# A change to a kernel

A Trainium2 kernel in raw Bass. Each change is traced through the code before it is run; then its result is given, and at the end why.

## The inputs

From the reference program:

~~~python
kernel_name = 'mk_xattn_ffn_d2_seqx_r4_8c0225'
~~~

The reference program's inputs, by name, type and shape:

~~~text
x: float32 [8, 256, 512]
ctx_512: float32 [8, 256, 128]
L0_xattn_Wq: float32 [512, 512]
L0_xattn_Wkv_expand: float32 [1024, 128]
L0_xattn_Wout: float32 [512, 512]
L0_ffn_W1: float32 [2048, 512]
L0_ffn_W2: float32 [512, 2048]
L1_xattn_Wq: float32 [2048, 512]
L1_xattn_w_kc_q: float32 [16, 128, 384]
L1_xattn_w_kc_kv: float32 [16, 128, 128]
L1_xattn_W_qr: float32 [16, 384, 64]
L1_xattn_W_kr: float32 [16, 128, 64]
L1_xattn_Wo: float32 [512, 2048]
L1_ffn_router_w: float32 [8, 512]
L1_ffn_down_w: float32 [8, 16, 512]
L1_ffn_up_w: float32 [8, 512, 16]
~~~

## The kernel

This version passes the check below. Parts that the changes do not touch are left out, as marked.

~~~python
from contextlib import ExitStack
import concourse.bass as bass
from concourse import mybir
F32 = mybir.dt.float32
F32R = mybir.dt.float32r
BF16 = mybir.dt.bfloat16
U32 = mybir.dt.uint32
ALU = mybir.AluOpType
ACT = mybir.ActivationFunctionType
AX = mybir.AxisListType
P = 128
B, S, D = 8, 256, 512
TPB = S // P
TILES = B * TPB
DC = D // P
CTX = 128
DMA = 16
EPS = 1e-5
H0, HD0 = 16, 32
GROUPS = H0 // 4
F = 2048
FC = F // P
MAGIC = 1.5 * 2.0 ** 23
H1, R1 = 16, 64
PAIRS = H1 // 2
E, EI = 8, 16
def products(pe, out, pairs, start=True, stop=True):
    last = None
# ... lines 29 to 31 left out
        last = pe.matmul(out, lh, rh, start=False, stop=stop and n == len(pairs) - 1)
# ... lines 33 to 35 left out
class Memory:
    def __init__(self, nc, phase):
        self.nc, self.phase, self.stack = nc, phase, ExitStack()
    def __enter__(self):
        self.stack.__enter__()
        return self
    def __exit__(self, *a):
        return self.stack.__exit__(*a)
    def sb(self, name, shape, dt=F32):
        return self.stack.enter_context(self.nc.sbuf_tensor(f"{self.phase}_{name}", shape, dt))
    def ps(self, name, shape, dt=F32):
        return self.stack.enter_context(self.nc.psum_tensor(f"{self.phase}_{name}", shape, dt))
    def sem(self, name):
# ... lines 49 to 54 stand in the diff
    return dve.bn_aggr(mean_var, stats)
def inverse_deviations(nc, phase, mv, rstd):
    with Memory(nc, phase) as m:
        var = m.sb("var", [P, TILES])
        dev = m.sb("dev", [P, TILES])
        sq = m.sb("sq", [P, TILES])
        var_ready, dev_ready = m.sem("var_ready"), m.sem("dev_ready")
        with m.block() as block:
            @block.vector
            def _(dve):
                dve.tensor_scalar(var[:, :], mv[:, :, 1], EPS, None, ALU.add).then_inc(var_ready, 1)
                dve.wait_ge(dev_ready, 1)
                dve.reciprocal(rstd[:, :], dev[:, :])
                dve.drain()
                dve.tensor_tensor(sq[:, :], rstd[:, :], rstd[:, :], ALU.mult)
                dve.drain()
                dve.tensor_tensor(sq[:, :], sq[:, :], var[:, :], ALU.mult)
                dve.drain()
                dve.tensor_scalar(sq[:, :], sq[:, :], -0.5, 1.5, ALU.mult, ALU.add)
                dve.drain()
                dve.tensor_tensor(rstd[:, :], rstd[:, :], sq[:, :], ALU.mult)
            @block.scalar
            def _(act):
                act.wait_ge(var_ready, 1)
                act.activation(dev[:, :], var[:, :], ACT.Sqrt).then_inc(dev_ready, 1)
# ... lines 80 to 92 left out
class Numbering:
    def __init__(self):
        full = [x for slot in slots_of() for x in slot if x[0] != "T"]
        first = [x for slot in slots_of(is_first=True) for x in slot if x[0] != "T"]
        self.per = len(full)
        self.per_hi = sum(kind_of(x) in SPLIT0 for x in full)
        self.at0 = len(BEGIN0) - (self.per - len(first))
        self.hi0 = sum(kind_of(x) in SPLIT0 for x in BEGIN0) - (
            self.per_hi - sum(kind_of(x) in SPLIT0 for x in first))
    def begin(self, b, slots, skipped=0, skipped_hi=0):
# ... lines 103 to 105 left out
            n, hi = len(BEGIN0), sum(kind_of(x) in SPLIT0 for x in BEGIN0)
        for slot in slots:
            for x in slot:
                if x[0] == "T":
                    continue
                out[x] = (b * self.per + n, b * self.per_hi + hi, n % 2 if self.per % 2 == 0 else None)
# ... lines 112 to 122 stand in the diff
            identf, maskf = ident, w.sb("maskf", [P, P])
            stats = w.sb("stats", [P, TILES, 6])
            raws = [raw[:, 0:2048].rearrange("p (c n) -> p c n", c=DC), raw[:, 2048:3072],
                    raw[:, 3072:5120].rearrange("p (c n) -> p c n", c=DC)]
            x_in, w_in, c_in = w.sem("x_in"), [w.sem(f"w_in{i}") for i in range(3)], w.sem("c_in")
            split_hi = w.sem("split_hi")
            XG = 4
            with w.block() as block:
                @block.sync
                def _(sp):
                    sp.dma_start(raws[0], io["wq0"].rearrange("(c p) n -> p c n", p=P)).then_inc(w_in[0], DMA)
                    sp.dma_start(raws[1], io["wkv0"]).then_inc(w_in[1], DMA)
                    sp.dma_start(raws[2], io["wo0"].rearrange("(c p) n -> p c n", p=P)).then_inc(w_in[2], DMA)
                    sp.dma_start(identf[:, :], io["ident"]).then_inc(c_in, DMA)
                    sp.dma_start(maskf[:, :], io["mask"]).then_inc(c_in, DMA)
                @block.gpsimd
                def _(pool):
                    pool.wait_ge(c_in, 2 * DMA)
                    pool.tensor_copy(identb[:, :], identf[:, :])
                    pool.tensor_copy(maskb[:, :], maskf[:, :])
                @block.scalar
                def _(act):
                    for g in range(TILES // XG):
                        act.dma_start(X[:, XG * g:XG * g + XG, :],
                                      io["x"].rearrange("(t p) d -> p t d", p=P)[:, XG * g:XG * g + XG, :]
                                      ).then_inc(x_in, DMA)
                    for i, hi in enumerate((wq_h, wkv_h, wo_h)):
                        act.wait_ge(w_in[i], DMA)
                        act.activation(hi[:], raws[i], ACT.Copy).then_inc(split_hi, 1)
                @block.vector
                def _(dve):
                    for i, (hi, lo) in enumerate(((wq_h, wq_l), (wkv_h, wkv_l), (wo_h, wo_l))):
                        dve.wait_ge(split_hi, i + 1)
                        dve.tensor_tensor(lo[:], raws[i], f32(hi[:]), ALU.subtract)
                    dve.wait_ge(x_in, TILES // XG * DMA)
                    for t in range(TILES):
                        dve.bn_stats(stats[:, t, :], X[:, t, :])
                    dve.drain()
# ... lines 161 to 173 stand in the diff
        probs = [m.sb(f"probs{i}", [P, 4 * 3 * P]) for i in range(2)]
        pT = m.sb("pT", [P, 4, 3 * P])
        c_h, c_l = m.sb("c_h", [P, 4, S], F32R), m.sb("c_l", [P, 4, S], F32R)
        stats, new_mv = m.sb("stats", [P, TPB, 6]), m.sb("new_mv", [P, TPB, 2])
        s_q0, s_q1 = m.ps("s_q0", [P, 4, P]), m.ps("s_q1", [P, 4, S])
        t_k0, t_k1 = m.ps("t_k0", [P, 4, S]), m.ps("t_k1", [P, 4, P])
        work = [m.ps(f"work{i}", [P, D]) for i in range(2)]
        ctx_in, ctx_hi, ctx_split = m.sem("ctx_in"), m.sem("ctx_hi"), m.sem("ctx_split")
        y_ready, v_ready, v_moved = m.sem("y_ready"), m.sem("v_ready"), m.sem("v_moved")
        worked, work_hi, work_free = m.sem("worked"), m.sem("work_hi"), m.sem("work_free")
        stacked = [m.sem(f"stacked{j}") for j in range(4)]
        scored, maxed, exped, normed = m.sem("scored"), m.sem("maxed"), m.sem("exped"), m.sem("normed")
        turned, evac_act, evac_dve = m.sem("turned"), m.sem("evac_act"), m.sem("evac_dve")
        SCALE = float(HD0) ** -0.5
# ... lines 188 to 191 left out
        L = B - 1
        count = lambda slots: (sum(x[0] != "T" for s in slots for x in s),
                               sum(kind_of(x) in SPLIT0 for s in slots for x in s))
        short = tuple(a - c for a, c in zip(count(slots_of()), count(slots_of(turns=False))))
        def all_batches(eng, begin, slots, end):
# ... lines 197 to 202 left out
            at = numbers.begin(L, last, *short)
# ... lines 204 to 206 left out
        with m.block() as block:
            @block.sync
            def _(sp):
# ... lines 210 to 213 left out
                def stack(b, n_proj3, is_begin=False):
                    sp.wait_ge(work_free, n_proj3 + 1)
                    for j in range(4):
                        if not is_begin:
                            sp.wait_ge(scored, (b * 4 + j) * 2 + 2)
                        src = slice(32 * j, 32 * j + 32)
                        for r, (q, k) in enumerate(((qk_h, qk_h), (qk_l, qk_h), (qk_h, qk_l))):
                            dst = slice(32 * r, 32 * r + 32)
# ... lines 222 to 234 left out
            def _(pe):
# ... lines 236 to 264 left out
                def piece(step, n, bank, slot, nb, ready):
# ... lines 266 to 273 left out
                    elif kind == "proj":
# ... lines 275 to 277 left out
                        cols = slice(i * P, (i + 1) * P)
# ... lines 279 to 309 left out
                def slots(b, steps, at):
                    for i, slot_steps in enumerate(steps):
                        scores(b, i)
                        for x in slot_steps:
# ... lines 314 to 327 left out
                            piece(x, at[x][0], at[x][2], slot, nb, ready)
                def end(at):
                    transpose_probs(B * 4 - 1, 3)
                    for x in at:
                        piece(x, at[x][0], at[x][2], B * 4 - 1, B, at["pv3'"][0] + 1)
# ... lines 333 to 338 stand in the diff
                        act.wait_ge(worked, n_v1 + 1)
                    act.activation(cT_h[:, :], ctx_raw[:, :], ACT.Copy).then_inc(ctx_hi, 1)
                def exponentials(slot, i, part):
                    act.wait_ge(maxed, 2 * slot + part + 1)
                    if part == 0 and (not isinstance(slot, int) or slot >= 2):
                        act.wait_ge(turned, 2 * slot - 2)
                    src, width = ((s_q0, P), (s_q1, S))[part]
                    for h in range(4):
                        at = part * 4 * P + h * width
                        m_at = part * 4 + h
                        last = act.activation(probs[i % 2][:, at:at + width], src[:, h, :], ACT.Exp,
                                              bias=neg_max[:, m_at:m_at + 1], scale=SCALE,
                                              accum_out=sums[:, m_at:m_at + 1])
                    last.then_inc(exped, 1)
                def copy_probs(slot):
                    act.wait_ge(turned, 2 * slot + 1)
                    act.activation(pT[:, :, 0:S], t_k0[:, :, :], ACT.Copy).then_inc(evac_act, 1)
# ... lines 356 to 400 left out
            def _(dve):
# ... lines 402 to 431 left out
                def piece(step, n, n_hi, bank, nb):
                    kind, i, out = kind_of(step), int(step.strip("'")[-1]), work[bank]
                    if kind in SPLIT0:
                        dve.wait_ge(work_hi, n_hi + 1)
                        if kind == "lnt":
                            hi = yT_h[:, :, i * P:(i + 1) * P]
                            lo, src = yT_l[:, :, i * P:(i + 1) * P], out[:, :].rearrange("p (c t) -> p c t", c=DC)
                        elif kind == "proj":
                            hi, lo = qk_h[:, :, i, :], qk_l[:, :, i, :]
                            src = out[:, :].rearrange("p (a t) -> p a t", a=2)
                        else:
                            hi, lo, src = c_h[:, i, :], c_l[:, i, :], out[:, 0:S]
# ... lines 444 to 451 left out
                    else:
                        tile = nb * TPB + i
                        xt = X[:, bass.ds(tile, 1), :].rearrange("p a d -> p (a d)")
# ... lines 455 to 470 left out
                def slots(b, steps, at):
                    for i, slot_steps in enumerate(steps):
# ... lines 473 to 483 left out
                        if i == 2 and "lnt0" in at:
                            normalise_y(b + 2)
                        if i == 3 and "lnt0" in at:
                            split_context(b + 2)
                def end(at):
                    copy_probs(B * 4 - 1)
# ... lines 490 to 708 stand in the diff
                        n = g * DC + c
                        if n >= 2:
                            pe.wait_ge(split_lo, n - 1)
                        for i in range(HB):
                            h = g * HB + i
                            last = pe.matmul(banks[2 + n % 2][:, i * R1:(i + 1) * R1], wq[:, h, c * P:(c + 1) * P],
                                             mid[:, h, :], start=True, stop=True)
                        last.then_inc(made, 1)
            @block.scalar
            def _(act):
                for g in range(2):
                    act.wait_ge(made, g + 1)
                    act.activation(mid[:, g * HB:(g + 1) * HB, :], banks[g][:, :].rearrange("p (h r) -> p h r", h=HB),
                                   ACT.Copy).then_inc(moved, 1)
                for n in range(2 * DC):
                    act.wait_ge(made, n + 3)
                    act.activation(A_h[:, n % DC, n // DC * D:(n // DC + 1) * D], banks[2 + n % 2][:, :], ACT.Copy
                                   ).then_inc(split_hi, 1)
            @block.vector
            def _(dve):
                for n in range(2 * DC):
                    cols = slice(n // DC * D, (n // DC + 1) * D)
# ... lines 731 to 759 stand in the diff
                    act.activation(VO_h[:, h, :], banks[h % 4][:, :], ACT.Copy).then_inc(split_hi, 1)
            @block.vector
            def _(dve):
                dve.wait_ge(kr_hi, 1)
                dve.tensor_tensor(kr_l[:, :], kr[:, :], f32(kr_h[:, :]), ALU.subtract)
                for h in range(H1):
# ... lines 766 to 778 stand in the diff
        ctx_sum = m.sb("ctx_sum", [P, 2, S])
        kv_h = [m.sb(f"kv_h{i}", [P, 2, S], F32R) for i in range(2)]
        kv_l = [m.sb(f"kv_l{i}", [P, 2, S], F32R) for i in range(2)]
        y = m.sb("y", [P, TPB, D])
        yT_h, yT_l = m.sb("yT_h", [P, DC, S], F32R), m.sb("yT_l", [P, DC, S], F32R)
        qk_h, qk_l = m.sb("qk_h", [P, 2 * S], F32R), m.sb("qk_l", [P, 2 * S], F32R)
        neg_max, sums, inv = m.sb("neg_max", [P, 4]), m.sb("sums", [P, 4]), m.sb("inv", [P, 4])
# ... lines 786 to 793 left out
        table_in, ctx_in, kv_ready = m.sem("table_in"), m.sem("ctx_in"), m.sem("kv_ready")
        y_ready = m.sem("y_ready")
        a_made, a_hi, a_free = m.sem("a_made"), m.sem("a_hi"), m.sem("a_free")
        b_made, b_hi, b_free = m.sem("b_made"), m.sem("b_hi"), m.sem("b_free")
        scored, maxed, exped, normed = m.sem("scored"), m.sem("maxed"), m.sem("exped"), m.sem("normed")
        turned, turn_hi, turn_lo = m.sem("turned"), m.sem("turn_hi"), m.sem("turn_lo")
        outed, added = m.sem("outed"), m.sem("added")
# ... lines 801 to 805 left out
        def b_no(b, slot, what, last=False):
# ... lines 807 to 819 left out
        with m.block() as block:
            @block.sync
            def _(sp):
                sp.dma_start(table[:], io["table"]).then_inc(table_in, DMA)
                sp.dma_start(ctx_raw[:], io["ctx1"][0:1, :, :, :].rearrange("b p a s -> p (b a) s")).then_inc(ctx_in, DMA)
                with sp.Fori(1, B) as b:
                    sp.wait_ge(kv_ready, b)
                    sp.dma_start(ctx_raw[:], io["ctx1"][bass.ds(b, 1), :, :, :].rearrange("b p a s -> p (b a) s")
                                 ).then_inc(ctx_in, DMA)
# ... lines 829 to 848 left out
            def _(pe):
                def transpose_y(b, t):
                    bank, free, n, made = ((bank_a, a_free, None, a_made), (bank_b, b_free, None, b_made))[t]
# ... lines 852 to 1053 left out
def layer1_experts(nc, io, out_dram, X, mv, rstd, ident):
    G = E * EI
    GE = G + E
    with Memory(nc, "d") as m:
# ... lines 1058 to 1062 left out
            w_in, split_hi = w.sem("w_in"), w.sem("split_hi")
            with w.block() as block:
                @block.sync
                def _(sp):
                    sp.dma_start(wd[:], io["wd"].rearrange("(c p) n -> p c n", p=P)).then_inc(w_in, DMA)
                    sp.dma_start(wu[:], io["wu"]).then_inc(w_in, DMA)
                    sp.dma_start(iota[:], io["iota"]).then_inc(w_in, DMA)
                @block.scalar
                def _(act):
                    act.wait_ge(w_in, 3 * DMA)
                    act.activation(wd_h[:], wd[:], ACT.Copy).then_inc(split_hi, 1)
                    act.activation(wu_h[:], wu[:], ACT.Copy).then_inc(split_hi, 1)
                @block.vector
                def _(dve):
                    dve.wait_ge(split_hi, 2)
                    dve.tensor_tensor(wd_l[:], wd[:], f32(wd_h[:]), ALU.subtract)
                    dve.tensor_tensor(wu_l[:], wu[:], f32(wu_h[:]), ALU.subtract)
# ... lines 1080 to 1082 left out
        neg_max, sums = m.sb("neg_max", [P, TPB]), m.sb("sums", [P, TPB])
        weight, top, index = m.sb("weight", [P, TPB, E]), m.sb("top", [P, TPB, 8]), m.sb("index", [P, TPB, 8], U32)
# ... lines 1085 to 1090 left out
        up = m.ps("up", [P, TPB, D])
# ... lines 1092 to 1094 left out
        upped, added, stored = m.sem("upped"), m.sem("added"), m.sem("stored")
        def after(eng, sem, n):
            if not isinstance(n, int) or n > 0:
                eng.wait_ge(sem, n)
        with m.block() as block:
            @block.sync
            def _(sp):
                dst = out_dram.rearrange("(t p) d -> p t d", p=P)
                with sp.Fori(0, B) as b:
                    sp.wait_ge(added, b * TPB + TPB)
                    sp.dma_start(dst[:, bass.ds(b * TPB, TPB), :], X[:, bass.ds(b * TPB, TPB), :]).then_inc(stored, DMA)
                sp.wait_ge(stored, B * DMA)
# ... lines 1107 to 1167 left out
            def _(dve):
# ... lines 1169 to 1182 left out
                def gates(b):
# ... lines 1184 to 1209 left out
                    units = act_h[:].rearrange("p t (e i) -> p (t e) i", e=E)
# ... lines 1211 to 1215 left out
                def add_output(b):
                    dve.wait_ge(upped, b + 1)
                    for t in range(TPB):
                        xt = X[:, bass.ds(b * TPB + t, 1), :].rearrange("p a d -> p (a d)")
                        dve.tensor_tensor(xt, xt, up[:, t, :], ALU.add).then_inc(added, 1)
# ... lines 1221 to 1238 left out
                add_output(B - 1)
def program(nc, io, out, until=9):
    with Memory(nc, "g") as g:
        X = g.sb("x", [P, TILES, D])
        mv = g.sb("mean_var", [P, TILES, 2])
# ... lines 1244 to 1254 stand in the diff
        done = g.sem("done")
        with g.block() as block:
            @block.sync
            def _(sp):
                sp.dma_start(out.rearrange("(t p) d -> p t d", p=P), X[:, :, :]).then_inc(done, DMA)
                sp.wait_ge(done, DMA)
# ... lines 1261 to 1298 left out
def kernel(**inputs):
# ... lines 1300 to 1304 left out
    io = {n: nc.dram_tensor(f"in_{n}", a.shape, mybir.dt.from_np(a.dtype), kind="ExternalInput").ap()
# ... lines 1306 to 1310 left out
~~~

## The check

Each version is built for the chip and then run in the instruction-level simulator with its race detector on. The run must end, and the outputs must be finite and agree with the reference within bounds. A version can fail by a data race, a semaphore race, a deadlock, NaN or inf, wrong values, a read of memory that it has not written, or a refusal by the build. The simulator fills memory that was never written with NaN and refuses most reads of bytes that still belong to an earlier tile.

## Change 1, to the kernel above

~~~diff
--- before.py
+++ after.py
@@ -49,6 +49,13 @@
         return self.stack.enter_context(self.nc.semaphore(f"{self.phase}_{name}"))
     def block(self):
         return self.nc.Block()
+class Store:
+    UNIT = 4 * 1024
+    def __init__(self, nc, memory, units):
+        self.nc, self.offset = nc, -(-nc.sbuf_base // 32) * 32
+        memory.sb("store", [P, units * self.UNIT // 4])
+    def place(self, name, start, shape, dt=F32):
+        return self.nc.alloc_sbuf_tensor_at(name, shape, dt, offset=self.offset + start * self.UNIT)[:]
 def tile_stats(dve, x_tile, stats, mean_var):
     dve.bn_stats(stats, x_tile)
     dve.drain()
@@ -112,11 +119,11 @@
                 n += 1
                 hi += kind_of(x) in SPLIT0
         return out
-def layer0_attention(nc, io, X, mv, rstd, ident, identb):
+def layer0_attention(nc, io, X, mv, rstd, ident, identb, store, w1_raw, w1_in):
     with Memory(nc, "a") as m:
-        wq_h, wq_l = m.sb("wq_h", [P, DC, D], F32R), m.sb("wq_l", [P, DC, D], F32R)
-        wkv_h, wkv_l = m.sb("wkv_h", [P, 2 * D], F32R), m.sb("wkv_l", [P, 2 * D], F32R)
-        wo_h, wo_l = m.sb("wo_h", [P, DC, D], F32R), m.sb("wo_l", [P, DC, D], F32R)
+        wq_h, wq_l, wo_h, wo_l = (store.place(name, at, [P, DC, D], F32R)
+                                  for name, at in (("wq0_h", 8), ("wq0_l", 10), ("wo0_h", 14), ("wo0_l", 16)))
+        wkv_h, wkv_l = store.place("wkv0_h", 12, [P, 2 * D], F32R), store.place("wkv0_l", 13, [P, 2 * D], F32R)
         maskb = m.sb("maskb", [P, P], BF16)
         with Memory(nc, "aw") as w:
             raw = w.sb("raw", [P, 5 * 1024])
@@ -161,13 +168,13 @@
                     for t in range(TILES):
                         dve.bn_aggr(mv[:, t, :], stats[:, t, :])
         inverse_deviations(nc, "as", mv, rstd)
-        y = m.sb("y", [P, TPB, D])
+        y = store.place("y0", 26, [P, TPB, D])
         yT_h, yT_l = m.sb("yT_h", [P, DC, S], F32R), m.sb("yT_l", [P, DC, S], F32R)
         ctx_raw = m.sb("ctx_raw", [P, S])
         cT_h, cT_l = m.sb("cT_h", [P, S], F32R), m.sb("cT_l", [P, S], F32R)
         qk_h, qk_l = m.sb("qk_h", [P, 2, GROUPS, S], F32R), m.sb("qk_l", [P, 2, GROUPS, S], F32R)
-        q_stack = m.sb("q_stack", [96, 4, GROUPS, S], F32R)
-        k_stack = m.sb("k_stack", [96, 4, GROUPS, S], F32R)
+        q_stack, k_stack = (store.place(name, at, [96, 4, GROUPS, S], F32R)
+                            for name, at in (("q_stack", 18), ("k_stack", 22)))
         V, next_V = m.sb("V", [P, TPB, D]), m.sb("next_V", [P, TPB, D])
         neg_max = m.sb("neg_max", [P, 8])
         sums, inv = m.sb("sums", [P, 8]), m.sb("inv", [P, 8])
@@ -333,6 +340,7 @@
                 all_batches(pe, begin, slots, end)
             @block.scalar
             def _(act):
+                act.dma_start(w1_raw, io["w1"].rearrange("(c p) n -> p c n", p=P)).then_inc(w1_in, DMA)
                 def split_context(nb, n_v1):
                     act.wait_ge(ctx_in, (nb + 1) * DMA)
                     if n_v1 is not None:
@@ -490,219 +498,247 @@
                     for x in at:
                         piece(x, *at[x], B - 1)
                 all_batches(dve, begin, slots, end)
-def layer0_feed_forward(nc, io, X, mv, rstd, ident, identb):
+def quantise_weights(nc, io, w1_raw, w2_raw, w1, w2, mean, w1_in):
+    CH = 4
+    with Memory(nc, "bw") as w:
+        raw, dst = ([a.rearrange("p c n -> p (c n)").rearrange("p (c n) -> p c n", c=CH) for a in pair]
+                    for pair in ((w1_raw, w2_raw), (w1, w2)))
+        part, total = w.sb("part", [P, 2, CH]), w.sb("total", [P, 2])
+        ones, scale = w.sb("ones", [P, P]), w.sb("scale", [P, 2])
+        all_sums = w.ps("all_sums", [P, 2])
+        w2_in, ones_ready = w.sem("w2_in"), w.sem("ones_ready")
+        act_summed, summed, crossed, rounded = w.sem("act_summed"), w.sem("summed"), w.sem("crossed"), w.sem("rounded")
+        with w.block() as block:
+            @block.sync
+            def _(sp):
+                for c in range(CH):
+                    sp.dma_start(w2_raw[:, c * FC // CH:(c + 1) * FC // CH, :],
+                                 io["w2"].rearrange("(k c p) n -> k p c n", p=P, k=CH)[c]).then_inc(w2_in, DMA)
+            @block.gpsimd
+            def _(pool):
+                pool.memset(ones[:, :], 1.0).then_inc(ones_ready, 1)
+            def arrived(eng, i):
+                if i == 0:
+                    eng.wait_ge(w1_in, DMA)
+                else:
+                    eng.wait_ge(w2_in, CH * DMA)
+            @block.tensor
+            def _(pe):
+                pe.wait_ge(ones_ready, 1)
+                for i in range(2):
+                    pe.wait_ge(summed, i + 1)
+                    pe.matmul(all_sums[:, i:i + 1], ones[:, :], total[:, i:i + 1], start=True, stop=True).then_inc(crossed, 1)
+            @block.vector
+            def _(dve):
+                def sums(i):
+                    arrived(dve, i)
+                    for c in range(CH // 2):
+                        dve.tensor_reduce(part[:, i, c:c + 1], raw[i][:, c, :], AX.X, ALU.add, apply_absolute_value=True)
+                    dve.drain()
+                    dve.wait_ge(act_summed, i + 1)
+                    dve.tensor_reduce(total[:, i:i + 1], part[:, i, :], AX.X, ALU.add).then_inc(summed, 1)
+                    dve.wait_ge(crossed, i + 1)
+                    dve.tensor_scalar(mean[:, i:i + 1], all_sums[:, i:i + 1], 1.0 / (F * D), 1e-5, ALU.mult, ALU.max)
+                    dve.drain()
+                    dve.reciprocal(scale[:, i:i + 1], mean[:, i:i + 1])
+                    dve.drain()
+                for i in range(2):
+                    sums(i)
+                    for c in range(CH):
+                        dve.tensor_scalar(raw[i][:, c, :], raw[i][:, c, :], scale[:, i:i + 1], 1.0, ALU.mult, ALU.min)
+                        dve.drain()
+                        dve.tensor_scalar(raw[i][:, c, :], raw[i][:, c, :], -1.0, MAGIC, ALU.max, ALU.add).then_inc(rounded, 1)
+            @block.scalar
+            def _(act):
+                for i in range(2):
+                    arrived(act, i)
+                    for c in range(CH // 2, CH):
+                        last = act.activation(dst[i][:, c, :], raw[i][:, c, :], ACT.Abs, accum_out=part[:, i, c:c + 1])
+                    last.then_inc(act_summed, 1)
+                    for c in range(CH):
+                        act.wait_ge(rounded, i * CH + c + 1)
+                        act.activation(dst[i][:, c, :], raw[i][:, c, :], ACT.Copy, bias=-MAGIC)
+def layer0_feed_forward(nc, io, X, mv, rstd, ident, identb, store, w1_raw, w1_in, ahead, ahead_in):
     with Memory(nc, "b") as m:
-        w1, w2 = m.sb("w1", [P, DC, F], BF16), m.sb("w2", [P, FC, D], BF16)
+        w2_raw = store.place("w2_raw", 8, [P, FC, D])
+        w1, w2 = store.place("w1", 18, [P, DC, F], BF16), store.place("w2", 22, [P, FC, D], BF16)
         mean = m.sb("mean", [P, 2])
-        with Memory(nc, "bw") as w:
-            raw = [w.sb("raw1", [P, DC, F]), w.sb("raw2", [P, FC, D])]
-            part, total = w.sb("part", [P, 2, FC]), w.sb("total", [P, 2])
-            ones, scale = w.sb("ones", [P, P]), w.sb("scale", [P, 2])
-            all_sums = w.ps("all_sums", [P, 2])
-            w_in, ones_ready, summed, crossed, rounded = (
-                [w.sem("w1_in"), w.sem("w2_in")], w.sem("ones_ready"), w.sem("summed"), w.sem("crossed"), w.sem("rounded"))
-            with w.block() as block:
-                @block.sync
-                def _(sp):
-                    sp.dma_start(raw[0][:], io["w1"].rearrange("(c p) n -> p c n", p=P)).then_inc(w_in[0], DMA)
-                    sp.dma_start(raw[1][:], io["w2"].rearrange("(c p) n -> p c n", p=P)).then_inc(w_in[1], DMA)
-                @block.gpsimd
-                def _(pool):
-                    pool.memset(ones[:, :], 1.0).then_inc(ones_ready, 1)
-                @block.tensor
-                def _(pe):
-                    pe.wait_ge(ones_ready, 1)
-                    pe.wait_ge(summed, 1)
-                    pe.matmul(all_sums[:, :], ones[:, :], total[:, :], start=True, stop=True).then_inc(crossed, 1)
-                @block.vector
-                def _(dve):
-                    for i in range(2):
-                        dve.wait_ge(w_in[i], DMA)
-                        dve.tensor_reduce(part[:, i, :], raw[i][:].rearrange("p c n -> p (c n)").rearrange(
-                            "p (c n) -> p c n", c=FC), AX.X, ALU.add, apply_absolute_value=True)
-                    dve.drain()
-                    dve.tensor_reduce(total[:, :], part[:, :, :], AX.X, ALU.add).then_inc(summed, 1)
-                    dve.wait_ge(crossed, 1)
-                    dve.tensor_scalar(mean[:, :], all_sums[:, :], 1.0 / (F * D), 1e-5, ALU.mult, ALU.max)
-                    dve.drain()
-                    dve.reciprocal(scale[:, :], mean[:, :])
-                    dve.drain()
-                    for i in range(2):
-                        dve.tensor_scalar(raw[i][:], raw[i][:], scale[:, i:i + 1], 1.0, ALU.mult, ALU.min)
-                        dve.drain()
-                        dve.tensor_scalar(raw[i][:], raw[i][:], -1.0, MAGIC, ALU.max, ALU.add).then_inc(rounded, 1)
-                @block.scalar
-                def _(act):
-                    for i, q in enumerate((w1, w2)):
-                        act.wait_ge(rounded, i + 1)
-                        act.activation(q[:], raw[i][:], ACT.Copy, bias=-MAGIC)
+        quantise_weights(nc, io, w1_raw, w2_raw, w1, w2, mean, w1_in)
         inverse_deviations(nc, "bs", mv, rstd)
         y, yr = m.sb("y", [P, D]), m.sb("yr", [P, D])
         xq = [m.sb(f"xq{i}", [P, D], BF16) for i in range(2)]
         xqT = m.sb("xqT", [P, DC, P], BF16)
-        s1 = m.sb("s1", [P, 2])
-        s2 = m.sb("s2", [P, 2])
+        s1, s2 = m.sb("s1", [P, 2]), m.sb("s2", [P, 2])
         h = [m.sb(f"h{i}", [P, F]) for i in range(2)]
         hr, hq = m.sb("hr", [P, F]), m.sb("hq", [P, F], BF16)
         hqT = m.sb("hqT", [P, FC, P], BF16)
-        amax, amax2, q_scale, q_scale2 = m.sb("amax", [P, 1]), m.sb("amax2", [P, 1]), m.sb("qs", [P, 1]), m.sb("qs2", [P, 1])
+        amax, unit, q_scale = m.sb("amax", [P, 2]), m.sb("unit", [P, 2]), m.sb("q_scale", [P, 2])
         stats, new_mv = m.sb("stats", [P, 6]), m.sb("new_mv", [P, 2])
         up = m.ps("up", [P, F])
         xT = m.ps("xT", [P, DC, P], BF16)
         hT = m.ps("hT", [P, FC, P], BF16)
         down = m.ps("down", [P, D])
         x_quant, x_turned, x_copied = m.sem("x_quant"), m.sem("x_turned"), m.sem("x_copied")
-        upped, silued, h_quant = m.sem("upped"), m.sem("silued"), m.sem("h_quant")
-        h_turned, h_act, h_dve, downed, added = m.sem("h_turned"), m.sem("h_act"), m.sem("h_dve"), m.sem("downed"), m.sem("added")
-        def tiles(tile):
-            with_loop = (TILES - 2) // 2
-            return with_loop
+        upped, silued = m.sem("upped"), m.sem("silued")
+        h_scaled, h_rounded, h_quant = m.sem("h_scaled"), m.sem("h_rounded"), m.sem("h_quant")
+        h_turned, h_copied, downed, added = m.sem("h_turned"), m.sem("h_copied"), m.sem("downed"), m.sem("added")
+        HALF = FC // 2
+        def all_steps(eng, step):
+            for t in range(-3, 1):
+                step(t, t % 2, t)
+            with eng.Fori(0, (TILES - 4) // 2) as r:
+                step(2 * r + 1, 1, None)
+                step(2 * r + 2, 0, None)
+            for t in range(TILES - 3, TILES):
+                step(t, t % 2, t)
+        def has(t, ahead):
+            return t is None or 0 <= t + ahead < TILES
+        def after(eng, sem, n):
+            if not isinstance(n, int) or n > 0:
+                eng.wait_ge(sem, n)
         with m.block() as block:
+            @block.sync
+            def _(sp):
+                wq, kcq, wqr, kckv = ahead
+                sp.dma_start(kcq, io["kcq"].rearrange("h (c p) k -> p h c k", p=P)).then_inc(ahead_in, DMA)
+                sp.dma_start(wqr, io["wqr"].rearrange("h (c p) r -> p h c r", p=P)).then_inc(ahead_in, DMA)
+                sp.dma_start(wq, io["wq1"].rearrange("(h k) d -> k h d", k=P)).then_inc(ahead_in, DMA)
+                sp.dma_start(kckv, io["kckv"].rearrange("h k d -> k h d")).then_inc(ahead_in, DMA)
             @block.tensor
             def _(pe):
-                def front(t, par):
-                    pe.wait_ge(x_quant, t + 1)
-                    if not isinstance(t, int) or t > 0:
-                        pe.wait_ge(x_copied, t)
-                    for c in range(DC):
-                        last = pe.transpose(xT[:, c, :], xq[par][:, c * P:(c + 1) * P], identb[:, :])
-                    last.then_inc(x_turned, 1)
-                    pe.wait_ge(x_copied, t + 1)
-                    for n in range(4):
-                        if n % 2 == 0 and (not isinstance(t, int) or t > 0):
-                            pe.wait_ge(silued, 2 * t - 1 + n // 2)
+                def step(t, par, at):
+                    if has(at, 0):
+                        pe.wait_ge(h_quant, t + 1)
+                        after(pe, h_copied, 2 * t)
+                        for c in range(FC):
+                            last = pe.transpose(hT[:, c, :], hq[:, c * P:(c + 1) * P], identb[:, :])
+                            if c == HALF - 1:
+                                last.then_inc(h_turned, 1)
+                        last.then_inc(h_turned, 1)
+                    if has(at, 2):
+                        pe.wait_ge(x_copied, t + 3)
+                        for n in range(4):
+                            if n % 2 == 0:
+                                after(pe, silued, 2 * t + 3 + n // 2)
+                            for c in range(DC):
+                                last = pe.matmul(up[:, n * D:(n + 1) * D], xqT[:, c, :], w1[:, c, n * D:(n + 1) * D],
+                                                 start=c == 0, stop=c == DC - 1)
+                            if n % 2:
+                                last.then_inc(upped, 1)
+                    if has(at, 0):
+                        after(pe, added, t)
+                        for c in range(FC):
+                            if c % HALF == 0:
+                                pe.wait_ge(h_copied, 2 * t + 1 + c // HALF)
+                            last = pe.matmul(down[:, :], hqT[:, c, :], w2[:, c, :], start=c == 0, stop=c == FC - 1)
+                        last.then_inc(downed, 1)
+                    if has(at, 3):
+                        pe.wait_ge(x_quant, t + 4)
+                        after(pe, x_copied, t + 3)
                         for c in range(DC):
-                            last = pe.matmul(up[:, n * D:(n + 1) * D], xqT[:, c, :], w1[:, c, n * D:(n + 1) * D],
-                                             start=c == 0, stop=c == DC - 1)
-                        if n % 2:
-                            last.then_inc(upped, 1)
-                def back(t):
-                    pe.wait_ge(h_quant, t + 1)
-                    if not isinstance(t, int) or t > 0:
-                        pe.wait_ge(h_act, t)
-                        pe.wait_ge(h_dve, t)
-                        pe.wait_ge(added, t)
-                    for c in range(FC):
-                        last = pe.transpose(hT[:, c, :], hq[:, c * P:(c + 1) * P], identb[:, :])
-                    last.then_inc(h_turned, 1)
-                    for c in range(FC):
-                        if c == 0:
-                            pe.wait_ge(h_act, t + 1)
-                        if c == FC // 2:
-                            pe.wait_ge(h_dve, t + 1)
-                        last = pe.matmul(down[:, :], hqT[:, c, :], w2[:, c, :], start=c == 0, stop=c == FC - 1)
-                    last.then_inc(downed, 1)
-                front(0, 0)
-                with pe.Fori(0, TILES // 2 - 1) as r:
-                    for par in range(2):
-                        front(2 * r + par + 1, 1 - par)
-                        back(2 * r + par)
-                front(TILES - 1, 1)
-                back(TILES - 2)
-                back(TILES - 1)
+                            last = pe.transpose(xT[:, c, :], xq[1 - par][:, c * P:(c + 1) * P], identb[:, :])
+                        last.then_inc(x_turned, 1)
+                all_steps(pe, step)
             @block.scalar
             def _(act):
-                def front(t, par):
-                    act.wait_ge(x_turned, t + 1)
-                    act.activation(xqT[:], xT[:], ACT.Copy).then_inc(x_copied, 1)
-                    if not isinstance(t, int) or t >= 2:
-                        act.wait_ge(h_quant, t - 1)
-                    for n in range(2):
-                        act.wait_ge(upped, 2 * t + n + 1)
-                        cols = slice(n * F // 2, (n + 1) * F // 2)
-                        act.activation(h[par][:, cols], up[:, cols], ACT.Silu, scale=s1[:, par:par + 1]
-                                       ).then_inc(silued, 1)
-                def back(t):
-                    act.wait_ge(h_turned, t + 1)
-                    act.activation(hqT[:, 0:FC // 2, :], hT[:, 0:FC // 2, :], ACT.Copy).then_inc(h_act, 1)
-                front(0, 0)
-                front(1, 1)
-                back(0)
-                with act.Fori(0, TILES // 2 - 1) as r:
-                    for par in range(2):
-                        front(2 * r + par + 2, par)
-                        back(2 * r + par + 1)
-                back(TILES - 1)
+                def step(t, par, at):
+                    if has(at, 0):
+                        for i in range(2):
+                            act.wait_ge(h_turned, 2 * t + i + 1)
+                            act.activation(hqT[:, i * HALF:(i + 1) * HALF, :], hT[:, i * HALF:(i + 1) * HALF, :], ACT.Copy
+                                           ).then_inc(h_copied, 1)
+                    if has(at, 1):
+                        act.wait_ge(h_scaled, t + 2)
+                        after(act, h_quant, t + 1)
+                        act.activation(hr[:, :], h[1 - par][:, :], ACT.Copy, scale=q_scale[:, 1:2], bias=MAGIC
+                                       ).then_inc(h_rounded, 1)
+                    if has(at, 2):
+                        for n in range(2):
+                            act.wait_ge(upped, 2 * t + n + 5)
+                            cols = slice(n * F // 2, (n + 1) * F // 2)
+                            act.activation(h[par][:, cols], up[:, cols], ACT.Silu, scale=s1[:, par:par + 1]
+                                           ).then_inc(silued, 1)
+                    if has(at, 3):
+                        act.wait_ge(x_turned, t + 4)
+                        act.activation(xqT[:], xT[:], ACT.Copy).then_inc(x_copied, 1)
+                all_steps(act, step)
             @block.vector
             def _(dve):
-                def quantise(src, rounded, dst, factor, scale):
-                    dve.drain()
-                    dve.tensor_scalar(factor, factor, 1e-5, None, ALU.max)
-                    dve.drain()
-                    dve.reciprocal(scale, factor)
-                    dve.drain()
-                    dve.tensor_scalar(scale, scale, 127.0, None, ALU.mult)
-                    dve.drain()
-                    dve.tensor_scalar(rounded, src, scale, MAGIC, ALU.mult, ALU.add)
-                    dve.drain()
-                    return dve.tensor_scalar(dst, rounded, -MAGIC, 127.0, ALU.add, ALU.min)
-                def quantise_tokens(t, par):
-                    if not isinstance(t, int) or t >= 2:
-                        dve.wait_ge(x_turned, t - 1)
-                    dve.tensor_scalar(y[:, :], X[:, bass.ds(t, 1), :].rearrange("p a d -> p (a d)"),
-                                      mv[:, bass.ds(t, 1), 0:1].rearrange("p a d -> p (a d)"),
-                                      rstd[:, bass.ds(t, 1)], ALU.subtract, ALU.mult)
-                    dve.drain()
-                    dve.tensor_reduce(amax[:, :], y[:, :], AX.X, ALU.max, apply_absolute_value=True)
-                    quantise(y[:, :], yr[:, :], xq[par][:, :], amax[:, :], q_scale[:, :])
-                    dve.tensor_scalar(s1[:, par:par + 1], amax[:, :], mean[:, 0:1], 1.0 / 127.0,
-                                      ALU.mult, ALU.mult).then_inc(x_quant, 1)
-                def quantise_hidden(t, par):
-                    dve.wait_ge(silued, 2 * t + 2)
-                    dve.tensor_reduce(amax2[:, :], h[par][:, :], AX.X, ALU.max, apply_absolute_value=True)
-                    quantise(h[par][:, :], hr[:, :], hq[:, :], amax2[:, :], q_scale2[:, :])
-                    dve.tensor_scalar(s2[:, par:par + 1], amax2[:, :], mean[:, 1:2], 1.0 / 127.0,
-                                      ALU.mult, ALU.mult).then_inc(h_quant, 1)
-                def finish(t, par):
+                def scales(i):
+                    dve.drain()
+                    dve.tensor_scalar(unit[:, i:i + 1], amax[:, i:i + 1], 1e-5, 1.0 / 127.0, ALU.max, ALU.mult)
+                    dve.drain()
+                    return dve.reciprocal(q_scale[:, i:i + 1], unit[:, i:i + 1])
+                def add_output(t, par):
                     dve.wait_ge(downed, t + 1)
                     xt = X[:, bass.ds(t, 1), :].rearrange("p a d -> p (a d)")
                     dve.scalar_tensor_tensor(xt, down[:, :], s2[:, par:par + 1], xt, ALU.mult, ALU.add
                                              ).then_inc(added, 1)
-                    dve.drain()
+                def scale_hidden(t, par):
+                    dve.wait_ge(silued, 2 * t + 2)
+                    dve.tensor_reduce(amax[:, 1:2], h[par][:, :], AX.X, ALU.max, apply_absolute_value=True)
+                    scales(1).then_inc(h_scaled, 1)
+                    dve.tensor_scalar(s2[:, par:par + 1], unit[:, 1:2], mean[:, 1:2], None, ALU.mult)
+                def quantise_tokens(t, par):
+                    after(dve, x_turned, t - 1)
+                    dve.tensor_scalar(y[:, :], X[:, bass.ds(t, 1), :].rearrange("p a d -> p (a d)"),
+                                      mv[:, bass.ds(t, 1), 0:1].rearrange("p a d -> p (a d)"),
+                                      rstd[:, bass.ds(t, 1)], ALU.subtract, ALU.mult)
+                    dve.drain()
+                    dve.tensor_reduce(amax[:, 0:1], y[:, :], AX.X, ALU.max, apply_absolute_value=True)
+                    scales(0)
+                    dve.tensor_scalar(s1[:, par:par + 1], unit[:, 0:1], mean[:, 0:1], None, ALU.mult)
+                    dve.drain()
+                    dve.tensor_scalar(yr[:, :], y[:, :], q_scale[:, 0:1], MAGIC, ALU.mult, ALU.add)
+                    dve.drain()
+                    dve.tensor_scalar(xq[par][:, :], yr[:, :], -MAGIC, 127.0, ALU.add, ALU.min).then_inc(x_quant, 1)
+                def quantise_hidden(t):
+                    dve.wait_ge(h_rounded, t + 1)
+                    after(dve, h_turned, 2 * t)
+                    dve.tensor_scalar(hq[:, :], hr[:, :], -MAGIC, 127.0, ALU.add, ALU.min).then_inc(h_quant, 1)
+                def new_stats(t):
+                    xt = X[:, bass.ds(t, 1), :].rearrange("p a d -> p (a d)")
                     tile_stats(dve, xt, stats[:, :], new_mv[:, :])
                     dve.drain()
                     dve.tensor_copy(mv[:, bass.ds(t, 1), :].rearrange("p a d -> p (a d)"), new_mv[:, :])
-                def tile(t, par, more):
-                    quantise_hidden(t, par)
-                    dve.wait_ge(h_turned, t + 1)
-                    dve.tensor_copy(hqT[:, FC // 2:FC, :], hT[:, FC // 2:FC, :]).then_inc(h_dve, 1)
-                    if more:
-                        quantise_tokens(t + 2, par)
-                    finish(t, par)
-                quantise_tokens(0, 0)
-                quantise_tokens(1, 1)
-                with dve.Fori(0, TILES // 2 - 1) as r:
-                    for par in range(2):
-                        tile(2 * r + par, par, True)
-                tile(TILES - 2, 0, False)
-                tile(TILES - 1, 1, False)
-def score_weights(nc, io, A_h, A_l):
+                def step(t, par, at):
+                    if has(at, -1):
+                        add_output(t - 1, 1 - par)
+                    if has(at, 1):
+                        scale_hidden(t + 1, 1 - par)
+                    if has(at, 3):
+                        quantise_tokens(t + 3, 1 - par)
+                    if has(at, 1):
+                        quantise_hidden(t + 1)
+                    else:
+                        dve.drain()
+                    if has(at, -1):
+                        new_stats(t - 1)
+                all_steps(dve, step)
+                add_output(TILES - 1, (TILES - 1) % 2)
+                dve.drain()
+                new_stats(TILES - 1)
+def score_weights(nc, io, A_h, A_l, ahead, ahead_in, wo, wo_in):
     with Memory(nc, "cw") as w:
-        kcq = w.sb("kcq", [P, H1, 3, P])
-        wqr = w.sb("wqr", [P, H1, 3, R1])
-        wq = w.sb("wq", [P, H1, D])
+        wq, kcq, wqr, _ = ahead
         mid = w.sb("mid", [P, H1, R1])
         banks = [w.ps(f"bank{i}", [P, D]) for i in range(4)]
-        w_in, made, moved, split_hi, split_lo = (
-            [w.sem(f"w_in{i}") for i in range(3)], w.sem("made"), w.sem("moved"), w.sem("split_hi"), w.sem("split_lo"))
+        made, moved, split_hi, split_lo = w.sem("made"), w.sem("moved"), w.sem("split_hi"), w.sem("split_lo")
         HB = D // R1
         with w.block() as block:
             @block.sync
             def _(sp):
-                sp.dma_start(kcq[:], io["kcq"].rearrange("h (c p) k -> p h c k", p=P)).then_inc(w_in[0], DMA)
-                sp.dma_start(wqr[:], io["wqr"].rearrange("h (c p) r -> p h c r", p=P)).then_inc(w_in[1], DMA)
-                sp.dma_start(wq[:], io["wq1"].rearrange("(h k) d -> k h d", k=P)).then_inc(w_in[2], DMA)
+                sp.wait_ge(made, 2)
+                sp.dma_start(wo, io["wo1"].rearrange("(h k) n -> k h n", k=P)).then_inc(wo_in, DMA)
             @block.tensor
             def _(pe):
-                pe.wait_ge(w_in[0], DMA)
-                pe.wait_ge(w_in[1], DMA)
+                pe.wait_ge(ahead_in, 4 * DMA)
                 for h in range(H1):
                     for c in range(3):
                         last = pe.matmul(banks[h // HB][:, h % HB * R1:(h % HB + 1) * R1], kcq[:, h, c, :], wqr[:, h, c, :],
                                          start=c == 0, stop=c == 2)
                     if h % HB == HB - 1:
                         last.then_inc(made, 1)
-                pe.wait_ge(w_in[2], DMA)
                 for g in range(2):
                     pe.wait_ge(moved, g + 1)
                     for c in range(DC):
@@ -731,29 +767,26 @@
                     dve.wait_ge(split_hi, n + 1)
                     dve.tensor_tensor(A_l[:, n % DC, cols], banks[2 + n % 2][:, :], f32(A_h[:, n % DC, cols]),
                                       ALU.subtract).then_inc(split_lo, 1)
-def value_weights(nc, io, kr_h, kr_l, VO_h, VO_l):
+def value_weights(nc, io, kr_h, kr_l, VO_h, VO_l, kckv, wo, wo_in):
     with Memory(nc, "cv") as w:
-        kckv, wo, kr = w.sb("kckv", [P, H1, CTX]), w.sb("wo", [P, H1, D]), w.sb("kr", [P, H1 * R1])
+        kr = w.sb("kr", [P, H1 * R1])
         banks = [w.ps(f"bank{i}", [P, D]) for i in range(4)]
-        w_in, made, split_hi, split_lo, kr_hi = (
-            [w.sem(f"w_in{i}") for i in range(3)], w.sem("made"), w.sem("split_hi"), w.sem("split_lo"), w.sem("kr_hi"))
+        kr_in, made, split_hi, split_lo, kr_hi = (
+            w.sem("kr_in"), w.sem("made"), w.sem("split_hi"), w.sem("split_lo"), w.sem("kr_hi"))
         with w.block() as block:
             @block.sync
             def _(sp):
-                sp.dma_start(kckv[:], io["kckv"].rearrange("h k d -> k h d")).then_inc(w_in[0], DMA)
-                sp.dma_start(wo[:], io["wo1"].rearrange("(h k) n -> k h n", k=P)).then_inc(w_in[1], DMA)
-                sp.dma_start(kr[:], io["kr"]).then_inc(w_in[2], DMA)
+                sp.dma_start(kr[:], io["kr"]).then_inc(kr_in, DMA)
             @block.tensor
             def _(pe):
-                pe.wait_ge(w_in[0], DMA)
-                pe.wait_ge(w_in[1], DMA)
+                pe.wait_ge(wo_in, DMA)
                 for h in range(H1):
                     if h >= 4:
                         pe.wait_ge(split_lo, h - 3)
                     pe.matmul(banks[h % 4][:, :], kckv[:, h, :], wo[:, h, :], start=True, stop=True).then_inc(made, 1)
             @block.scalar
             def _(act):
-                act.wait_ge(w_in[2], DMA)
+                act.wait_ge(kr_in, DMA)
                 act.activation(kr_h[:, :], kr[:, :], ACT.Copy).then_inc(kr_hi, 1)
                 for h in range(H1):
                     act.wait_ge(made, h + 1)
@@ -766,13 +799,14 @@
                     dve.wait_ge(split_hi, h + 1)
                     dve.tensor_tensor(VO_l[:, h, :], banks[h % 4][:, :], f32(VO_h[:, h, :]), ALU.subtract
                                       ).then_inc(split_lo, 1)
-def layer1_attention(nc, io, X, mv, rstd, ident):
+def layer1_attention(nc, io, X, mv, rstd, ident, store, ahead, ahead_in):
     with Memory(nc, "c") as m:
-        A_h, A_l = m.sb("A_h", [P, DC, H1 * R1], F32R), m.sb("A_l", [P, DC, H1 * R1], F32R)
-        score_weights(nc, io, A_h, A_l)
+        A_h, A_l = (store.place(name, at, [P, DC, H1 * R1], F32R) for name, at in (("A_h", 18), ("A_l", 22)))
+        VO_h, VO_l = (store.place(name, at, [P, H1, D], F32R) for name, at in (("VO_h", 0), ("VO_l", 8)))
+        wo, wo_in = store.place("wo1", 8, [P, H1, D]), m.sem("wo_in")
+        score_weights(nc, io, A_h, A_l, ahead, ahead_in, wo, wo_in)
         kr_h, kr_l = m.sb("kr_h", [P, H1 * R1], F32R), m.sb("kr_l", [P, H1 * R1], F32R)
-        VO_h, VO_l = m.sb("VO_h", [P, H1, D], F32R), m.sb("VO_l", [P, H1, D], F32R)
-        value_weights(nc, io, kr_h, kr_l, VO_h, VO_l)
+        value_weights(nc, io, kr_h, kr_l, VO_h, VO_l, ahead[3], wo, wo_in)
         inverse_deviations(nc, "cs", mv, rstd)
         table = m.sb("table", [P, 4, S])
         ctx_raw = m.sb("ctx_raw", [P, 4, S])
@@ -1244,11 +1278,16 @@
         rstd = g.sb("rstd", [P, TILES])
         ident = g.sb("ident", [P, P])
         identb = g.sb("identb", [P, P], BF16)
-        layer0_attention(nc, io, X, mv, rstd, ident, identb)
+        store = Store(nc, g, 28)
+        w1_raw = store.place("w1_raw", 0, [P, DC, F])
+        ahead = (store.place("wq1", 0, [P, H1, D]), store.place("kcq", 8, [P, H1, 3, P]),
+                 store.place("wqr", 14, [P, H1, 3, R1]), store.place("kckv", 26, [P, H1, CTX]))
+        w1_in, ahead_in = g.sem("w1_in"), g.sem("ahead_in")
+        layer0_attention(nc, io, X, mv, rstd, ident, identb, store, w1_raw, w1_in)
         if until >= 2:
-            layer0_feed_forward(nc, io, X, mv, rstd, ident, identb)
+            layer0_feed_forward(nc, io, X, mv, rstd, ident, identb, store, w1_raw, w1_in, ahead, ahead_in)
         if until >= 3:
-            layer1_attention(nc, io, X, mv, rstd, ident)
+            layer1_attention(nc, io, X, mv, rstd, ident, store, ahead, ahead_in)
         if until >= 4:
             layer1_experts(nc, io, out, X, mv, rstd, ident)
             return
~~~

### Trace

1. The diff in order.
- New `Store`: one `[P, units*1024]` fp32 tensor and views placed by 4 KiB unit.
- Layer 0 attention: wq/wkv/wo splits, `y`, `q_stack`, `k_stack` become views. The scalar queue loads `w1_raw`, increment `w1_in`.
- `quantise_weights` replaces the old quantise block: chunks of 2048, ACT `Abs` sums, semaphores `act_summed`, `summed`, `crossed`, `rounded`, `w2_in`.
- The feed-forward becomes one software pipeline, `all_steps`, with four DMAs on `ahead_in`.
- `score_weights` and `value_weights` take preloaded views; `wo` loads after `made` 2.
- `layer1_attention`: A and VO become views. `program` builds the store, 28 units.

2. Unit map, by bytes per partition.
- Attention: w1_raw 32768 B = 0-8, wq_h 8-10, wq_l 10-12, wkv 12 and 13, wo_h 14-16, wo_l 16-18, q_stack 16384 B = 18-22, k_stack 22-26, y0 26-27. Disjoint.
- Feed-forward: w1_raw 0-8, w2_raw 8-16, w1 (bf16, 16384 B) 18-22, w2 22-26. Disjoint.
- Ahead: wq1 0-8, kcq 24576 B = 8-14, wqr 12288 B = 14-17, kckv 8192 B = 26-28. These cover only w1_raw, w2_raw and free units, and are issued in the block after the quantise and `bs` blocks.
- Layer 1: A_h 18-22, A_l 22-26, VO_h 0-8, VO_l 8-16, wo 8-16. VO_l and wo share bytes; step 8 takes that.

3. Space in attention, in bytes. g: X 32768, mean_var 128, rstd 64, ident 512, identb 256, store 114688, giving 148416. m: maskb 256, yT 8192, ctx_raw 1024, cT 2048, qk 16384, V 8192, neg_max/sums/inv 96, probs 12288, pT 6144, c 8192, stats and new_mv padded to 96, giving 62912. Sum 211328 against 208 KiB = 212992. It fits with 1664 B left. The earlier `aw` scratch (20 KiB plus) is freed before `yT_h`. Layer 1: 148416 plus the printed buffers (kr 8192, table 4096, ctx_raw 4096, ctx_sum 2048, kv 8192, y 4096, yT 8192, qk 4096) is 191424, leaving about 21 KB for lines 786 to 793, left out; that total cannot be formed.

4. The w1 prefetch. Writer: `act.dma_start(w1_raw, ...).then_inc(w1_in, DMA)`, in a g-level semaphore. Does anything touch units 0-8 before? No attention view does. Readers DVE and ACT both call `arrived(…, 0)`, waiting 16. For w2, four DMAs share `w2_in`; the Trainium skill's page on DMA warns that a partial count proves nothing, but the only wait is for 64, the full total. `(k c p) n` with k=4 gives c=4, matching `w2_raw[:, 4c:4c+4, :]`.

5. Quantise, i=0. DVE reduces chunks 0 and 1 into `part`, drains, waits `act_summed` 1. ACT runs Abs on chunks 2 and 3 with fp32 `accum_out`, then increments. DVE totals, `summed` 1, PE `crossed` 1, then mean and reciprocal with drains. May DVE overwrite raw chunk 2 while ACT reads it? `act_summed` was met first, and ScalarE is FIFO. Four in-place pairs give `rounded` 1..4; ACT copies chunk c at c+1. i=1: ACT Abs follows its four copies, whose waits are already granted, so `act_summed` 2 arrives. `rounded` 5..8 matches `i*CH+c+1`. The matmul for column 1 clears only written bits and follows the read of column 0. Abs writing junk into bf16 `dst` is overwritten by the Copy. All of w1 and w2 is written.

6. Pipeline, trips t = -3..0, then 1..12, then 13, 14, 15: 19 steps, parity of t throughout.
- t=-3: DVE tokens 0, x_quant 1; PE x_turned 1; ACT x_copied 1.
- t=-2: PE up of tile 0 needs x_copied 1; the silued waits are -1 and 0, skipped. ACT waits upped 1, 2, exactly those increments.
- t=-1: DVE waits silued 2, h_scaled 1; ACT waits h_scaled 1, h_rounded 1; DVE h_quant 1.
- t=5: PE waits h_quant 6 (DVE step 4), h_copied 10 (ACT step 4), x_copied 8, silued 13 and 14 (ACT step 4), added 5 (DVE step 5's first act, needing downed 5 from PE step 4), h_copied 11 and 12, x_quant 9. DVE waits silued 14, x_turned 7, h_rounded 7, h_turned 12. ACT waits h_turned 11 and 12, h_scaled 7, upped 15 and 16, x_turned 9. Is there a cycle? h_rounded 7 needs only PE's first transposes and h_scaled 7, both without later-step needs.
- t=15: DVE add_output(14), drain, stats; then downed 16, drain, stats(15). No cycle.

7. Reuse in the pipeline.
- `h[par]` for tile t+2: tile t was reduced before h_scaled t+2, and ACT's own earlier read of it is covered by its wait for h_quant t+1, which DVE sets after h_rounded t+1.
- `hr`: ACT waits h_quant t+1. `hq`: DVE waits h_turned 2(t+1). `hqT`: ACT's write follows transposes issued after the previous down matmuls, and matmuls complete in order. `xqT`: likewise.
- `s1[u%2]`: rewritten after scale_hidden met both silus of tile u-2. `s2`: the old value is used by add_output at the step's head, with drains before the rewrite. `q_scale[:,1:2]`: rewritten after h_rounded was awaited.
- Banks: hT half 0 is 8*256 = 2048 B, one bank, so ACT reads it while PE writes the other; `up` halves are two banks each. `down` and `xT` wait on `added` and `x_copied`.
- X read by new_stats after add_output: drains in `scales`, else the explicit `dve.drain()`.
- Values: hr = h*scale + MAGIC in fp32 on ACT rounds to the integer; hq removes MAGIC and clamps at 127. `unit` carries the 1/127 in both scales.

8. Layer 1 setup. PE waits `ahead_in` 64, the total of four DMAs. Can wo land on kcq or wqr while read? SP waits `made` 2, set at h=15 after all their matmuls. VO_h over wq1: a later block. VO_l[:, h, :] and wo[:, h, :] are the same 2048 B. DVE writes after split_hi h+1, which needs `made` h+1, the completion of the matmul that read wo[:, h, :]. Matmul h+1 reads the next 2048 B. kckv at 26-28 is overwritten by nothing, and PE already waited for it.

9. Operands: PSUM is touched only by PE, ACT and DVE; the per-partition `scale` on ACT Copy matches the engine's scale operand. Whether `alloc_sbuf_tensor_at` and `sbuf_base` behave as named rests on the builder; the start is rounded to 32 and computed before the store is allocated, so they coincide if allocation rises from the base.

10. No step found a fault. The riskiest access is VO_l written over wo, closed by `dve.wait_ge(split_hi, h + 1)` behind `act.wait_ge(made, h + 1)`. The residual risk is space in unseen layer 1 lines. The forecast is a pass.

Verdict before the run: it passes the check (chance of passing: 80 in 100).

### Result

The version passed the check.

## Why change 1 passed

A near version was refused by the build:

~~~text
AssertionError: ran out of SBUF while allocating tensor a_c_l (dt.float32r[128, 4, 256]); need 4096B, have 1600B (base=227744, top=229344)
  line 1347, in kernel: program(nc, io, out)
  line 1286, in program: layer0_attention(nc, io, X, mv, rstd, ident, identb, store, w1_in)
  line 181, in layer0_attention: c_h, c_l = m.sb("c_h", [P, 4, S], F32R), m.sb("c_l", [P, 4, S], F32R)
  line 45, in sb: return self.stack.enter_context(self.nc.sbuf_tensor(f"{self.phase}_{name}", shape, dt))
~~~

From that version to this one (the hunks that bear on the fault; 12 others are left out):

~~~diff
--- before.py
+++ after.py
@@ -167,11 +169,11 @@
                         dve.bn_aggr(mv[:, t, :], stats[:, t, :])
         inverse_deviations(nc, "as", mv, rstd)
-        y = m.sb("y", [P, TPB, D])
+        y = store.place("y0", 26, [P, TPB, D])
         yT_h, yT_l = m.sb("yT_h", [P, DC, S], F32R), m.sb("yT_l", [P, DC, S], F32R)
         ctx_raw = m.sb("ctx_raw", [P, S])
         cT_h, cT_l = m.sb("cT_h", [P, S], F32R), m.sb("cT_l", [P, S], F32R)
         qk_h, qk_l = m.sb("qk_h", [P, 2, GROUPS, S], F32R), m.sb("qk_l", [P, 2, GROUPS, S], F32R)
-        q_stack, k_stack = (store.view(at, 4, F32R)[0:96, :].rearrange("p (j g t) -> p j g t", j=4, g=GROUPS)
-                            for at in (18, 22))
+        q_stack, k_stack = (store.place(name, at, [96, 4, GROUPS, S], F32R)
+                            for name, at in (("q_stack", 18), ("k_stack", 22)))
         V, next_V = m.sb("V", [P, TPB, D]), m.sb("next_V", [P, TPB, D])
         neg_max = m.sb("neg_max", [P, 8])
~~~

A tight place is SBUF space in layer 0 attention, because the 28-unit store holds 114688 B for the whole kernel. The near version kept `y = m.sb("y", [P, TPB, D])`, 4096 B of its own. Its build stopped at `a_c_l` with "need 4096B, have 1600B (base=227744, top=229344)", which is 2496 B short.

This version has `y = store.place("y0", 26, [P, TPB, D])`. That returns 4096 B, so `c_l` starts at 223648 and ends at 227744. `stats` and `new_mv` then take 96 B if rounded to 32, leaving about 1504 B.

The rule is the allocator's limit, given by the message. The Trainium skill's SBUF page gives the approximate 208 KiB behind it.

Unit 26 is safe to share. During attention no other view covers it. `kckv`, placed at 26, is loaded only in the later feed-forward block.

Another overlap, `VO_l` on `wo1`, holds through `act.wait_ge(made, h + 1)` and then `dve.wait_ge(split_hi, h + 1)`. Each head's 2048 B are rewritten after the matmul that read them.

The near version also lacked the `else: dve.drain()` between `add_output(14)` and `new_stats(14)` at step 15. The refusal came first, so that gap was not run.

On a chip. No chip run of this version is shown, and a pass in the simulator leaves that open.

The trace in hindsight. The forecast was right. Step 3 decided it, with the unit map of step 2, but three of its statements fail.
- Step 3, "1664 B left": the message's top and base put the spare at about 1504 B, 160 less.
- Step 3, "against 208 KiB = 212992": the base and top imply about 212832 B.
- Step 3, "the printed buffers … is 191424": this omits layer 1's `neg_max`, `sums` and `inv`, 96 B at 32 each, giving 191520.

Step 6, "needs only PE's first transposes and h_scaled 7": ACT also waits for `h_quant` 6, set in DVE's step 4, so there is still no cycle.

The pass settles step 9's doubt about placed tensors and step 3's unseen layer 1 lines as far as fitting goes. Step 6's drain at t=15 is present here.

To carry over. When a kernel-long store is added beside per-phase buffers, add up the fullest phase in bytes and check that each buffer moved into the store uses units that are idle for its whole life, or, as `VO_l` on `wo1`, that its bytes are each rewritten only after what read them has completed.
